# A change to a kernel

A Trainium2 kernel in raw Bass for eight cores. Each change is traced through the code before it is run; then its result is given, and at the end why.

## The inputs

From the reference program:

~~~python
kernel_name = 'mk_perceiver_d1_seqx_r2_bfb7d6'
~~~

The reference program's inputs, by name, type and shape, before any split over the cores:

~~~text
x: float32 [16, 64, 512]
ctx_768: float32 [16, 512, 384]
L0_xattn_Wq: float32 [512, 512]
L0_xattn_bq: float32 [512]
L0_xattn_Wk: float32 [384, 512]
L0_xattn_bk: float32 [512]
L0_xattn_Wv: float32 [384, 512]
L0_xattn_bv: float32 [512]
L0_xattn_Wo: float32 [512, 512]
L0_xattn_bo: float32 [512]
L0_attn_w_qkv: float32 [512, 3072]
L0_attn_w_out: float32 [1024, 512]
L0_attn_b_out: float32 [512]
L0_attn_ln_gamma: float32 [512]
L0_attn_ln_beta: float32 [512]
L0_ffn_W_fc: float32 [2048, 512]
L0_ffn_b_fc: float32 [2048]
L0_ffn_A_fc: float32 [16, 512]
L0_ffn_B_fc: float32 [2048, 16]
L0_ffn_W_proj: float32 [512, 2048]
L0_ffn_b_proj: float32 [512]
L0_ffn_A_proj: float32 [16, 2048]
L0_ffn_B_proj: float32 [512, 16]
~~~

## The kernel

This version passes the check below. Parts that the changes do not touch are left out, as marked.

~~~python
from contextlib import ExitStack
import numpy as np
import concourse.bass as bass
from concourse import mybir
from concourse.alu_op_type import AluOpType as ALU
ACT = mybir.ActivationFunctionType
F32 = mybir.dt.float32
F32R = mybir.dt.float32r
I32 = mybir.dt.int32
X, XY = mybir.AxisListType.X, mybir.AxisListType.XY
CORES = 8
P = 128
DMA = 16
BANK = 512
SBUF_FROM, SBUF_TO = 16512, 229144
B, Q, S, D, C = 2, 64, 512, 512, 384
TOK = B * Q
DC, CC, SC = D // P, C // P, S // P
HEADS, LHEADS, DH = 16, 32, 32
PAIRS = HEADS // 2
INNER = LHEADS * DH
G = INNER // P
F = 2048
FT = F // P
R = 16
LR = 32
# ... lines 27 to 31 left out
VW = DH + 1
# ... lines 33 to 36 left out
NORM_EPS = (1e-5, 1e-5, 1e-6, 1e-5)
PIECES = (4, 5, 0, 1, 2, 3)
class Arena:
    def __init__(self, nc, at, to):
        self.nc, self.at, self.to = nc, at, to
    def place(self, name, shape, dtype=F32):
        size = 4 * int(np.prod(shape[1:]))
        t = self.nc.alloc_sbuf_tensor_at(name, shape, dtype, offset=self.at)
        self.last = self.at
        self.at += -(-size // 32) * 32
        assert self.at <= self.to, (name, self.at, self.to)
        return t
    def over(self, name, shape, dtype):
        return self.nc.alloc_sbuf_tensor_at(name, shape, dtype, offset=self.last)
def perceiver(nc, a, out):
    with ExitStack() as st:
        def sem(name):
            return st.enter_context(nc.semaphore(name))
        pairs = [st.enter_context(nc.psum_tensor(f"banks{i}", [P, 2, BANK], F32)) for i in range(4)]
        keep = Arena(nc, SBUF_FROM, SBUF_TO)
        place = keep.place
# ... lines 58 to 71 stand in the diff
        ctxsum, ctxmean, uniform = place("ctxsum", [P, CC, B]), place("ctxmean", [P, CC, B]), place("uniform", [P, DC, B])
        mean_parts, both_parts = place("mean_parts", [P, CC, 2, B], F32R), place("both_parts", [2 * B, B])
        lowest = place("lowest", [P, 1])
        bounds = [place(f"bounds{i}", [P, 1]) for i in range(2)]
        rawmax = [place(f"rawmax{i}", [P, 1]) for i in range(2)]
        negmax = [place(f"negmax{i}", [P, 1]) for i in range(2)]
# ... lines 78 to 83 left out
        hscale, unscale = place("hscale", [P, 1]), place("unscale", [P, LR])
        no_use = place("no_use", [P, 1])
        aT_raw = place("aT_raw", [P, DC + FT, R])
        mid_at = keep.at
        wq, wo, wqkv = place("wq", [P, DC, D]), place("wo", [P, DC, D]), place("wqkv", [P, 6, DC, BANK])
        mid_to = keep.at
# ... lines 90 to 93 left out
        act_of = Arena(nc, rows_of.at, mid_to)
        xT_high, xT_low = act_of.place("xT_high", [P, DC, TOK], F32R), act_of.place("xT_low", [P, DC, TOK], F32R)
        h_high, h_low = act_of.place("h_high", [P, FT, TOK], F32R), act_of.place("h_low", [P, FT, TOK], F32R)
        aT, b_pj = act_of.place("aT", [P, DC, 2 * R], F32R), act_of.place("b_pj", [3 * LR, D], F32R)
        u_fc, u_pj = act_of.place("u_fc", [3 * LR, TOK], F32R), act_of.place("u_pj", [3 * LR, TOK], F32R)
        u_raw, u_rows = act_of.place("u_raw", [LR, TOK]), act_of.place("u_rows", [P, LR])
        o_rows = act_of.place("o_rows", [P, D])
        bpj_raw = act_of.over("bpj_raw", [3 * LR, D], F32)
        first_pieces = Arena(nc, mid_to - 16 * 1024, mid_to)
        assert act_of.at <= first_pieces.at
        h_rows = first_pieces.place("h_rows", [P, F])
        bfc_raw = first_pieces.over("bfc_raw", [3 * LR, F], F32)
        b_fc = first_pieces.place("b_fc", [3 * LR, F], F32R)
        ffw_at = keep.at
        wfc_raw = place("wfc_raw", [P, DC, F])
        wfc = keep.over("wfc", [P, DC, F], F32R)
        wpj_raw = place("wpj_raw", [P, FT, D + 2 * R])
        wpj = keep.over("wpj", [P, FT, D + 2 * R], F32R)
        early = Arena(nc, ffw_at, keep.at)
        wkh, wk_raw = early.place("wkh", [P, DC, CC, P], F32R), early.place("wk_raw", [P, DC, CC, P])
        wkl = early.over("wkl", [P, DC, CC, P], F32R)
        cth, ctl, ctx_raw = [], [], []
        for b in range(B):
            cth.append(early.place(f"cth{b}", [P, CC, S], F32R))
            ctx_raw.append(early.place(f"ctx_raw{b}", [P, CC, S]))
            ctl.append(early.over(f"ctl{b}", [P, CC, S], F32R))
# ... lines 120 to 122 left out
        work_at = keep.at
        work_to = SBUF_TO
        cross = Arena(nc, work_at, work_to)
        keys[0] = cross.place("keys0", [P, PAIRS, S], F32R)
        vals = [cross.place(f"vals{b}", [P, SC, HEADS, VW]) for b in range(B)]
        at = cross.place("at", [P, DC, B, Q])
        bq_rows = cross.over("bq_rows", [DC, P], F32)
        q_high, q_low = (cross.place(n, [P, PAIRS, B, 2 * Q], F32R) for n in ("q_high", "q_low"))
        probs = [cross.place(f"probs{i}", [P, S]) for i in range(2)]
        probsT = [cross.place(f"probsT{i}", [P, S]) for i in range(2)]
        wv_raw = cross.place("wv_raw", [P, CC, D])
        latent = Arena(nc, work_at, work_to)
        wout = latent.place("wout", [P, G, D])
        qkT = latent.place("qkT", [P, 2 * G, TOK])
        lvals = [latent.place(f"lvals{b}", [P, LHEADS // 2, 2, DH]) for b in range(B)]
        lprobs = latent.place("lprobs", [P, G, 4, Q])
        lprobsT = latent.place("lprobsT", [P, LHEADS // 2, TOK])
        louts = latent.place("louts", [P, G, TOK])
        y_rows = latent.place("y_rows", [P, D])
        U, S_ps, T_ps, O_ps = ([pair[:, i, :] for i in range(2)] for pair in pairs)
        lscore_banks = (pairs[0], pairs[3])
        norm_banks = (O_ps[1], T_ps[0])
        y_banks, y2_banks = (O_ps[0], T_ps[1]), (U[0], U[1])
        wk_loaded, ctx0_loaded = [sem(f"wk_loaded{i}") for i in range(3)], [sem(f"ctx0_loaded{c}") for c in range(CC)]
        ctx1_loaded, wv_loaded, x_loaded, wq_loaded, wo_loaded = (sem(n) for n in ("ctx1_loaded", "wv_loaded", "x_loaded", "wq_loaded", "wo_loaded"))
        cols_loaded, bq_loaded, rows_loaded, rows_copied = sem("cols_loaded"), sem("bq_loaded"), sem("rows_loaded"), sem("rows_copied")
        rest_loaded, rest_seen = [sem(f"rest_loaded{i}") for i in range(RING)], sem("rest_seen")
        wqkv_loaded, wout_loaded = [sem(f"wqkv_loaded{i}") for i in range(6)], sem("wout_loaded")
        wfc_loaded, wpj_loaded = [sem(f"wfc_loaded{i}") for i in range(4)], [sem(f"wpj_loaded{i}") for i in range(4)]
        lora_loaded, bfc_loaded, bpj_loaded, stored = sem("lora_loaded"), sem("bfc_loaded"), sem("bpj_loaded"), sem("stored")
        ident_ready, ones_set, consts_set = sem("ident_ready"), sem("ones_set"), sem("consts_set")
        wk_high, wk_low, ctx_high, ctx_low, wv_high, wv_low = (sem(n) for n in ("wk_high", "wk_low", "ctx_high", "ctx_low", "wv_high", "wv_low"))
        mean_ready = sem("mean_ready")
        half_seen, moments_ready, eps_added, rstd_ready, xn_ready, xn_turned, xnT_ready = sem("half_seen"), sem("moments_ready"), sem("eps_added"), sem("rstd_ready"), sem("xn_ready"), sem("xn_turned"), sem("xnT_ready")
        raw_used, q_ready, q_is_high, q_spread = sem("raw_used"), sem("q_ready"), sem("q_is_high"), sem("q_spread")
        unit_ready, k_high, k_low, v_ready = sem("unit_ready"), sem("k_high"), sem("k_low"), sem("v_ready")
        scores_ready, rawmax_ready, max_ready, exp_done, clamped = (sem(n) for n in ("scores_ready", "rawmax_ready", "max_ready", "exp_done", "clamped"))
        turned, pv_ready, sum_inverted, out_taken = (sem(n) for n in ("turned", "pv_ready", "sum_inverted", "out_taken"))
        probs_copied = sem("probs_copied")
# ... lines 162 to 171 stand in the diff
        a_high, a_low, bfc_high, bpj_high, bfc_low, bpj_low = (sem(n) for n in ("a_high", "a_low", "bfc_high", "bpj_high", "bfc_low", "bpj_low"))
        u_ready, u_step, u_packed, u_summed = (sem(n) for n in ("u_ready", "u_step", "u_packed", "u_summed"))
        xT_is_high, xT_is_low = sem("xT_is_high"), sem("xT_is_low")
        h_ready, gelu_done, h_turned, h_is_high, h_is_low = (sem(n) for n in ("h_ready", "gelu_done", "h_turned", "h_is_high", "h_is_low"))
        hscale_ready, unscale_ready, unscale_turned = sem("hscale_ready"), sem("unscale_ready"), sem("unscale_turned")
        halves_set, half_out, z_ready, o_ready = sem("halves_set"), sem("half_out"), sem("z_ready"), sem("o_ready")
# ... lines 178 to 184 left out
        WK_PARTS = slice(0, 1), slice(1, 2), slice(2, DC)
        def own(e):
            return slice(64 * e, 64 * e + 64)
        def unit_bank(w):
            return (U + S_ps)[w] if w < DC else U[w % 2]
# ... lines 190 to 196 left out
        def output_half(i):
            return slice((1 - i) * D // 2, (2 - i) * D // 2)
# ... lines 199 to 202 left out
        def latent_values(k, b, e):
            to = lvals[b][64 * e:64 * e + 64, 8 * k:8 * k + 8, e, :]
            return to, S_ps[k][64 * b:64 * b + 64, :].rearrange("p (j e d) -> p j e d", j=8, e=2)[:, :, e, :]
        def all_maxima(w):
            return (S_ps[1], S_ps[0])[w][:, 0:P]
        def octet(o):
            return lprobs[:, 4 * (o // 2):4 * (o // 2) + 4, 2 * (o % 2):2 * (o % 2) + 2, :]
        def queries(r):
            return T_ps[1][32 * r:32 * r + 32, :].rearrange("p (c b q) -> p c b q", c=DC, b=B)
# ... lines 212 to 219 left out
        def _(sp):
            for c in range(CC):
                sp.dma_start(ctx_raw[0][:, c, :], a["ctx"][:, 0, c, :]).then_inc(ctx0_loaded[c], DMA)
            sp.dma_start(wk_raw[:, WK_PARTS[1]], a["wk"][:, WK_PARTS[1]]).then_inc(wk_loaded[1], DMA)
            sp.dma_start(col_biases[:], a["col_biases"]).then_inc(cols_loaded, DMA)
            sp.dma_start(bq_rows[:], a["bq"]).then_inc(bq_loaded, DMA)
            sp.dma_start(wk_raw[:, WK_PARTS[2]], a["wk"][:, WK_PARTS[2]]).then_inc(wk_loaded[2], DMA)
# ... lines 227 to 232 stand in the diff
                    sp.wait_ge(*seen(i - RING))
                sp.dma_start(buffer(i)[:], a["rest"][:, i * REST:(i + 1) * REST]).then_inc(rest_loaded[(i + 2) % RING], DMA)
            for piece, last in zip(PIECES, (9, 9, 11, 12, 13, 13)):
                sp.wait_ge(*seen(last))
                sp.dma_start(wqkv[:, piece], a["wqkv"][:, piece]).then_inc(wqkv_loaded[piece], DMA)
                if piece == PIECES[1]:
                    sp.dma_start(wo[:], a["wo"]).then_inc(wo_loaded, DMA)
            sp.dma_start(aT_raw[:], a["aT"]).then_inc(lora_loaded, DMA)
            sp.wait_ge(unit_ready, len(UNITS))
            for i in range(4):
                sp.dma_start(wfc_raw[:, i, :], a["wfc"][:, i, :]).then_inc(wfc_loaded[i], DMA)
            sp.wait_ge(scores_ready, PAIRS)
            sp.dma_start(wout[:], a["wout"]).then_inc(wout_loaded, DMA)
            sp.wait_ge(scores_ready, B * PAIRS)
            sp.wait_ge(uniform_turned, 1)
            for i in range(4):
                sp.dma_start(wpj_raw[:, 4 * i:4 * i + 4, 0:D], a["wpj"][:, 4 * i:4 * i + 4, :]).then_inc(wpj_loaded[i], DMA)
            sp.wait_ge(piece_ready, 2)
            sp.dma_start(bfc_raw[:], a["b_fc"]).then_inc(bfc_loaded, DMA)
            sp.wait_ge(piece_ready, 6)
            sp.dma_start(bpj_raw[:], a["b_pj"]).then_inc(bpj_loaded, DMA)
            for i in range(2):
                sp.wait_ge(o_ready, i + 1)
                cols = output_half(i)
                sp.dma_start(out[:, cols], o_rows[:, cols]).then_inc(stored, DMA)
            sp.wait_ge(stored, 2 * DMA)
        @block.gpsimd
        def _(pool):
            pool.memset(ident[:], 0.0).then_inc(ident_ready, 1)
            pool.wait_ge(ident_ready, 1)
            pool.affine_select(out=ident[:], in_=ident[:], compare_op=ALU.not_equal, fill=1.0, base=0,
                               pattern=[[-1, P]], channel_multiplier=1).then_inc(ident_ready, 1)
            pool.memset(q_high[:].bitcast(F32), 0.0).then_inc(consts_set, 1)
            pool.memset(q_low[:].bitcast(F32), 0.0).then_inc(consts_set, 1)
            pool.memset(power[:], -0.5).then_inc(consts_set, 1)
# ... lines 268 to 273 stand in the diff
                pool.tensor_tensor(rstd[:], variance[:], power[:], ALU.pow).then_inc(rstd_ready, 1)
            invert_deviation(0)
            invert_deviation(1)
            pool.wait_ge(xn_ready, 4)
            pool.wait_ge(pv_ready, B * PAIRS)
            for b in range(B):
                pool.memset(lvals[b][:], 0.0).then_inc(lvals_zeroed, 1)
            pool.wait_ge(rows_copied, 2)
            pool.tensor_tensor(resid[:], resid[:], beta_rows[:], ALU.add).then_inc(beta_added, 1)
            def lnormalise(o):
                pool.wait_ge(lsum_inverted, o + 1)
                pool.tensor_tensor(octet(o), octet(o), rowsum[o % 2][:].unsqueeze(3).to_broadcast((P, 4, 2, Q)), ALU.mult).then_inc(lnormed, 1)
            def fc_whole(i):
                pool.wait_ge(fc_rounded, 2 * i + 2)
                pool.tensor_scalar(wfc[:, i, :], wfc_raw[:, i, :], -MAGIC, 1.0, ALU.add, ALU.mult).then_inc(fc_ready, 1)
# ... lines 289 to 299 left out
            rows = slice(2 * LR, 3 * LR)
            pool.tensor_tensor(b_pj[rows], bpj_raw[rows], b_pj[rows].bitcast(F32), ALU.subtract).then_inc(bpj_low, 1)
        @block.scalar
        def _(act):
            def unit(w):
# ... lines 305 to 309 left out
                else:
                    act.copy(vals[b][:, u, :, 0:DH], unit_bank(w)[:].rearrange("p (h d) -> p h d", h=HEADS)).then_inc(v_ready, 1)
            def take_norm(k):
                for half in range(2):
                    act.wait_ge(xn_turned, 2 * k + half + 1)
                    act.copy(xnT[:, 2 * half:2 * half + 2, :], turned_norm(half)).then_inc(xnT_ready, 1)
            def exponentials(n):
# ... lines 317 to 320 left out
                act.activation(probs[n % 2][:], S_ps[n % 2][:], ACT.Exp, bias=negmax[n % 2][:],
                               accum_out=nansum[:, n:n + 1]).then_inc(exp_done, 1)
            def high_keys_weights(part):
                act.wait_ge(wk_loaded[part], DMA)
                act.copy(wkh[:, WK_PARTS[part]], wk_raw[:, WK_PARTS[part]]).then_inc(wk_high, 1)
            def first_high_context(c):
                act.wait_ge(ctx0_loaded[c], DMA)
                act.activation(cth[0][:, c, :], ctx_raw[0][:, c, :], ACT.Copy, accum_out=ctxsum[:, c, 0:1]).then_inc(ctx_high, 1)
            def high_context(c):
                act.wait_ge(ctx1_loaded, DMA)
                act.activation(cth[1][:, c, :], ctx_raw[1][:, c, :], ACT.Copy, accum_out=ctxsum[:, c, 1:2]).then_inc(ctx_high, 1)
# ... lines 332 to 334 left out
            act.dma_start(resid[:], a["x"]).then_inc(x_loaded, DMA)
# ... lines 336 to 347 left out
            act.copy(wvh[:], wv_raw[:]).then_inc(wv_high, 1)
# ... lines 349 to 356 left out
            for r in (2, 3):
                act.copy(high_queries(r, r ^ 2), high_queries(r, r).bitcast(F32)).then_inc(q_is_high, 1)
            unit(4)
            def copy_turned(n):
# ... lines 361 to 363 left out
                act.copy(probsT[n % 2][:], T_ps[n % 2][:]).then_inc(probs_copied, 1)
            high_context(1)
            unit(5)
            for n in range(B * PAIRS):
                exponentials(n)
                if n in BESIDE:
                    unit(BESIDE[n])
                if n >= 1:
# ... lines 372 to 377 stand in the diff
            take_norm(1)
            act.wait_ge(rows_spread, 2)
            act.copy(beta_rows[:], U[1][:]).then_inc(rows_copied, 1)
            def piece(k):
                act.wait_ge(piece_ready, k + 1)
                i = (0, 2, 1, 3)[k]
                act.copy(qkT[:, 4 * i:4 * i + 4, :], by_chunk((S_ps + T_ps)[k][:])).then_inc(piece_copied, 1)
            def values(k):
                act.wait_ge(piece_ready, 5 + k)
                act.wait_ge(lvals_zeroed, B)
                for b, e in ((0, 0), (0, 1), (1, 0), (1, 1)):
                    to, bank = latent_values(k, b, e)
                    act.copy(to, bank).then_inc(lvals_ready, 1)
# ... lines 391 to 394 left out
            def copy_lturned(o):
                act.wait_ge(lturned, o + 1)
                act.copy(lprobsT[:, 4 * o:4 * o + 4, :], by_chunk(T_ps[o % 2][:])).then_inc(lturned_copied, 1)
            def take_louts(half):
                act.wait_ge(lpv_ready, half + 1)
                act.copy(louts[:, 4 * half:4 * half + 4, :], by_chunk(S_ps[half][:])).then_inc(louts_ready, 1)
            def fc_round(i, halves=(0, 1)):
                cols = slice(halves[0] * F // 2, (halves[-1] + 1) * F // 2)
                act.activation(wfc_raw[:, i, cols], wfc_raw[:, i, cols], ACT.Copy, scale=winv[:, 0:1], bias=MAGIC).then_inc(fc_rounded, len(halves))
# ... lines 404 to 460 left out
        def _(dve):
            def half_statistics(src, half):
                dve.bn_stats(stats[:, half, :], src).then_inc(half_seen, 1)
            def moments_of_halves(k):
                dve.wait_ge(half_seen, 2 * k + 2)
                dve.bn_aggr(moments[:], stats[:]).then_inc(moments_ready, 1)
                dve.wait_ge(moments_ready, k + 1)
                dve.tensor_scalar(variance[:], moments[:, 1:2], NORM_EPS[k], None, ALU.add).then_inc(eps_added, 1)
            def normalise():
                for half in range(2):
                    cols = slice(half * D // 2, (half + 1) * D // 2)
                    dve.tensor_scalar(xn[:, cols], resid[:, cols], moments[:, 0:1], rstd[:], ALU.subtract, ALU.mult).then_inc(xn_ready, 1)
            def low(dst, raw, high, done):
                dve.tensor_tensor(dst, raw, high.bitcast(F32), ALU.subtract).then_inc(done, 1)
# ... lines 475 to 517 left out
            low(wvl[:], wv_raw[:], wvh[:], wv_low)
# ... lines 519 to 525 left out
            def maximum(n):
                dve.wait_ge(scores_ready, n + 1)
                dve.tensor_reduce(rawmax[n % 2][:], S_ps[n % 2][:], X, ALU.max, negate=True).then_inc(rawmax_ready, 1)
# ... lines 529 to 535 left out
            def take_outputs(g):
# ... lines 537 to 541 left out
                dst = outs[:, b, half * P:(half + 1) * P].rearrange("p (h e) -> p h e", h=4)
                dve.tensor_tensor(dst, o[:, :, 0:DH], rsum[:].unsqueeze(2).to_broadcast((P, 4, DH)), ALU.mult).then_inc(out_taken, 1)
            def bias_outputs(g):
                b, half = g // 2, g % 2
                chunks = slice(2 * half, 2 * half + 2)
                dve.wait_ge(outs_turned, g + 1)
                dve.tensor_tensor(at[:, chunks, b, :], U[1 - b][:, half * P:(half + 1) * P].rearrange("p (k q) -> p k q", k=2),
# ... lines 549 to 555 stand in the diff
            low_keys_weights(0)
            for r in range(4):
                split_queries(r, 1)
            for n in range(N):
                if n + 1 < N:
                    maximum(n + 1)
# ... lines 562 to 570 left out
                if n == 0:
                    for c in range(CC):
                        dve.wait_ge(ctx_high, CC + c + 1)
                        low(ctl[1][:, c, :], ctx_raw[1][:, c, :], cth[1][:, c, :], ctx_low)
                if n == 4:
                    dve.tensor_scalar(ctxmean[:], ctxsum[:], 1.0 / S, None, ALU.mult).then_inc(mean_ready, 1)
                    dve.wait_ge(mean_ready, 1)
                    dve.tensor_copy(mean_parts[:, :, 0, :], ctxmean[:]).then_inc(mean_ready, 1)
                    dve.wait_ge(mean_ready, 2)
                    low(mean_parts[:, :, 1, :], ctxmean[:], mean_parts[:, :, 0, :], mean_ready)
                    dve.wait_ge(ident_ready, 2)
# ... lines 582 to 587 stand in the diff
                if n == 14:
                    bias_outputs(0)
                    bias_outputs(1)
                    dve.wait_ge(uniform_turned, 1)
                    dve.tensor_tensor(uniform[:], U[0][:, DC * Q:DC * Q + DC * B].rearrange("p (k b) -> p k b", k=DC), bv.unsqueeze(2).to_broadcast((P, DC, B)), ALU.add).then_inc(uniform_ready, 1)
            dve.wait_ge(exp_done, N)
            dve.wait_ge(rest_seen, RESTS // 2)
            dve.tensor_tensor(isnan[:], nansum[:], nansum[:], ALU.not_equal).then_inc(nan_step, 1)
            dve.wait_ge(nan_step, 1)
            dve.tensor_reduce(anynan[:], isnan[:], X, ALU.max).then_inc(nan_step, 1)
            bias_outputs(2)
            dve.wait_ge(nan_summed, 1)
            dve.wait_ge(uniform_ready, 1)
            dve.wait_ge(at_biased, 3)
            choose(slice(0, 2), slice(0, 2))
            choose(slice(2, 4), slice(0, 1))
# ... lines 604 to 606 left out
            choose(slice(2, 4), slice(1, 2))
            for half in range(2):
                cols = slice(half * D // 2, (half + 1) * D // 2)
                dve.wait_ge(y_ready, half + 1)
                dve.tensor_tensor(resid[:, cols], y_banks[half][:, 0:D // 2], resid[:, cols], ALU.add).then_inc(x_ready, 1)
                dve.wait_ge(x_ready, half + 1)
                half_statistics(resid[:, cols], half)
            moments_of_halves(1)
            dve.wait_ge(rstd_ready, 2)
            normalise()
            def lmaximum(o):
# ... lines 618 to 621 left out
                dve.tensor_tensor(octet(o).rearrange("p g r k -> p r g k"), s, rowmax[o % 2][:].unsqueeze(3).to_broadcast((P, 2, 4, Q)), ALU.subtract).then_inc(shifted, 1)
            def lsum(o):
# ... lines 624 to 626 left out
                dve.tensor_reduce(rowsum[o % 2][:], octet(o), X, ALU.add).then_inc(lsum_ready, 1)
# ... lines 628 to 634 left out
            def fc_last_whole():
                dve.wait_ge(fc_rounded, 8)
                dve.tensor_scalar(wfc[:, 3, :], wfc_raw[:, 3, :], MAGIC, None, ALU.subtract).then_inc(fc_last_ready, 1)
            def pj_whole(i):
                dve.wait_ge(pj_rounded, i + 1)
                dve.tensor_scalar(wpj[:, 4 * i:4 * i + 4, 0:D], wpj_raw[:, 4 * i:4 * i + 4, 0:D], MAGIC, None, ALU.subtract).then_inc(pj_ready, 1)
            def pj_part(i):
                part_max(1, i, wpj_raw[:, 4 * i:4 * i + 4, 0:D], wpj_loaded[i], XY)
            def whole_max(w):
# ... lines 644 to 646 left out
                dve.tensor_scalar(spread_max[:], ident[:], wmax[:, w:w + 1], None, ALU.mult).then_inc(max_spread, 1)
            def scales(w):
# ... lines 649 to 651 left out
                dve.tensor_scalar(wscale[:, w:w + 1], allmax[:, w:w + 1], 1.0 / QMAX, None, ALU.mult).then_inc(scale_step, 1)
# ... lines 653 to 655 left out
                dve.tensor_scalar(wtwice[:, w:w + 1], winv[:, w:w + 1], LORA, None, ALU.mult).then_inc(scale_step, 1)
            def low_rows(k):
                dve.wait_ge(bfc_high, k + 1)
                rows, cols = slice(2 * LR, 3 * LR), slice(k * F // 2, (k + 1) * F // 2)
                low(b_fc[rows, cols], bfc_raw[rows, cols], b_fc[rows, cols], bfc_low)
# ... lines 661 to 670 left out
            lsum(2)
            lsum(3)
            for i in range(3):
                pj_part(i)
            dve.wait_ge(a_high, 2)
            low(aT[:, :, R:2 * R], aT_raw[:, 0:DC], aT[:, :, 0:R], a_low)
# ... lines 677 to 682 stand in the diff
            latent_statistics(0)
            scales(1)
            latent_statistics(1)
            moments_of_halves(2)
            dve.wait_ge(rows_copied, 1)
            for half in range(2):
                cols = slice(half * D // 2, (half + 1) * D // 2)
                dve.scalar_tensor_tensor(y_rows[:, cols], y2_banks[half][:, 0:D // 2], moments[:, 0:1], gamma_rows[:, cols], ALU.subtract, ALU.mult).then_inc(y2_step, 1)
# ... lines 691 to 705 stand in the diff
            dve.wait_ge(rstd_ready, 4)
            dve.tensor_scalar(hscale[:], rstd[:], wscale[:, 0:1], None, ALU.mult).then_inc(hscale_ready, 1)
            dve.tensor_scalar(unscale[:], variance[:].to_broadcast((P, LR)), rstd[:], winv[:, 0:1], ALU.mult, ALU.mult).then_inc(unscale_ready, 1)
            def pack(w, u, bank, rows):
                dve.wait_ge(u_ready, w + 1)
                dve.wait_ge(u_step, 3 * w + 1)
                dve.tensor_scalar(u_raw[0:rows, :], bank[0:rows, 0:TOK], wtwice[0:rows, w:w + 1], None, ALU.mult).then_inc(u_step, 1)
                dve.wait_ge(u_step, 3 * w + 2)
                dve.tensor_copy(u[0:LR, :], u_raw[:]).then_inc(u_step, 1)
                dve.tensor_copy(u[2 * LR:3 * LR, :], u_raw[:]).then_inc(u_packed, 1)
                dve.wait_ge(u_step, 3 * w + 3)
                low(u[LR:2 * LR, :], u_raw[:], u[0:LR, :], u_packed)
            low_rows(0)
            dve.wait_ge(unscale_turned, 1)
            dve.tensor_copy(u_raw[:], T_ps[1][0:LR, 0:TOK]).then_inc(u_step, 1)
            dve.memset(u_rows[:, R:LR], 1.0 / LORA).then_inc(halves_set, 1)
# ... lines 722 to 726 left out
            for k in range(4):
# ... lines 728 to 730 left out
                low(h_low[:, 4 * k:4 * k + 4, :], by_chunk((T_ps + U)[k][:]), h_high[:, 4 * k:4 * k + 4, :], h_is_low)
            dve.wait_ge(u_summed, 1)
            dve.wait_ge(u_packed, 2)
            dve.tensor_reduce(u_rows[:, 0:R], O_ps[0][:, D // 2:D // 2 + 2 * R].rearrange("p (i r) -> p r i", i=2), X, ALU.add).then_inc(u_step, 1)
            dve.wait_ge(bpj_low, 1)
            dve.scalar_tensor_tensor(o_rows[:, output_half(0)], O_ps[0][:, 0:D // 2], wscale[:, 1:2], resid[:, output_half(0)], ALU.mult, ALU.add).then_inc(half_out, 1)
            pack(1, u_pj, S_ps[0], LR)
            dve.wait_ge(half_out, 1)
            for i in range(2):
                cols = output_half(i)
                dve.wait_ge(z_ready, i + 1)
                dve.scalar_tensor_tensor(o_rows[:, cols], (S_ps[1], O_ps[1])[i][:, 0:D // 2], wscale[:, 1:2], (o_rows, resid)[i][:, cols], ALU.mult, ALU.add).then_inc(o_ready, 1)
        @block.tensor
        def _(pe):
            def unit(w):
# ... lines 746 to 752 left out
                else:
                    cols = slice(u * P, (u + 1) * P)
# ... lines 755 to 761 left out
                for k, (l, r) in enumerate(ops):
# ... lines 763 to 768 left out
                    mm = pe.matmul(unit_bank(w)[:], l, r, start=(k == 0), stop=(k == len(ops) - 1))
                mm.then_inc(unit_ready, 1)
            def turn_norm(k):
                for half in range(2):
                    pe.wait_ge(xn_ready, 2 * k + half + 1)
                    for c in range(2):
                        at_c = (2 * half + c) * P
                        mm = pe.transpose(norm_banks[half][:, c * P:(c + 1) * P], xn[:, at_c:at_c + P], ident[:])
                    mm.then_inc(xn_turned, 1)
            def keep_warm(times, bank=S_ps[1]):
                for _ in range(times):
                    pe.matmul(bank[:, 0:P], ones[:], ones[:], start=True, stop=True)
# ... lines 781 to 794 left out
            for m in range(DC):
                for c in range(DC):
                    mm = pe.matmul(T_ps[1][:, m * P:(m + 1) * P], wq[:, c, m * P:(m + 1) * P], xnT[:, c, :], start=False, stop=(m == DC - 1 and c == DC - 1))
# ... lines 798 to 814 left out
            def turn_probs(n):
# ... lines 816 to 818 left out
                for c in range(SC):
                    mm = pe.transpose(T_ps[n % 2][:, c * P:(c + 1) * P], probs[n % 2][:, c * P:(c + 1) * P], ident[:])
                mm.then_inc(turned, 1)
            def weighted_values(n):
                b, j, g = n // PAIRS, n % PAIRS, n // 4
                pe.wait_ge(probs_copied, n + 1)
                pe.wait_ge(v_ready, 4 * b + 4)
                if j % 4 == 0 and g >= 2:
                    pe.wait_ge(out_taken, g - 1)
                for c in range(SC):
                    for e in range(2):
                        head = vals[b][:, c].rearrange("p (g e j) d -> p g j e d", g=2, e=2)[:, j // 4, j % 4, e]
                        mm = pe.matmul(O_ps[g % 2][own(e), (j % 4) * VW:(j % 4 + 1) * VW], probsT[n % 2][:, c * P + e * Q:c * P + (e + 1) * Q], head,
                                       start=(c == 0), stop=(c == SC - 1))
                mm.then_inc(pv_ready, 1)
            def turn_outputs(g):
                b, half = g // 2, g % 2
                pe.wait_ge(out_taken, g + 1)
                pe.transpose(U[1 - b][:, half * P:(half + 1) * P], outs[:, b, half * P:(half + 1) * P], ident[:]).then_inc(outs_turned, 1)
            def uniform_values(c):
                pe.wait_ge(mean_ready, 4)
                pe.wait_ge(*used_up(len(UNITS) - 2))
                for wv in (wvh, wvl):
                    mm = pe.matmul(U[0][0:2 * B, :], mean_parts[:, c].rearrange("p i b -> p (i b)"), wv[:, c, :], start=(c == 0 and wv is wvh), stop=(c == CC - 1 and wv is wvl))
                if c == CC - 1:
                    mm.then_inc(uniform_summed, 1)
            def turn_uniform():
                pe.wait_ge(uniform_copied, 1)
                for k in range(DC):
                    mm = pe.matmul(U[0][:, DC * Q + k * B:DC * Q + (k + 1) * B], uniform_rows[:, k * P:(k + 1) * P], both_parts[:], start=True, stop=True)
                mm.then_inc(uniform_turned, 1)
            def project_attention(half, chunks):
                for k in chunks:
                    mm = pe.matmul(y_banks[half][:, 0:D // 2], at[:, k].rearrange("p b q -> p (b q)"), wo[:, k, half * D // 2:(half + 1) * D // 2], start=False, stop=(k == DC - 1))
                    if k == DC - 1:
                        mm.then_inc(y_ready, 1)
            N = B * PAIRS
            scores(0)
            unit(5)
            for n in range(N):
                if n + 1 < N:
# ... lines 860 to 864 left out
                if n >= 2:
                    weighted_values(n - 2)
                if n == 11:
                    for c in range(CC):
                        uniform_values(c)
                if n == 13:
                    pe.wait_ge(*used_up(len(UNITS) - 1))
                    turn_outputs(0)
# ... lines 873 to 891 stand in the diff
            turn_outputs(3)
            project_attention(1, range(0, 2))
# ... lines 894 to 901 stand in the diff
            def piece(k):
                pe.wait_ge(wqkv_loaded[PIECES[k]], DMA)
                for m in range(4):
                    for c in range(DC):
                        if k == 0 and m == 0 and c % 2 == 0:
                            pe.wait_ge(xnT_ready, 2 + c // 2 + 1)
                        mm = pe.matmul((S_ps + T_ps)[k][:, m * P:(m + 1) * P], wqkv[:, PIECES[k], c, m * P:(m + 1) * P], xnT[:, c, :], start=(c == 0), stop=(c == DC - 1))
                    if m == 3:
                        mm.then_inc(piece_ready, 1)
            def values(k, beside=None):
                pe.wait_ge(wqkv_loaded[PIECES[4 + k]], DMA)
                pe.wait_ge(piece_copied, k + 1)
                for c in range(DC):
                    mm = pe.matmul(S_ps[k][:], xnT[:, c, :], wqkv[:, PIECES[4 + k], c, :], start=(c == 0), stop=(c == DC - 1))
                    if c == DC - 1:
                        mm.then_inc(piece_ready, 1)
                    if beside is not None and c == 1:
                        lscores(beside)
            def lscores(half):
# ... lines 921 to 926 left out
                for pair in range(2):
                    for g in range(4 * half, 4 * half + 4):
                        for i in range(2):
                            rows = slice(32 * (2 * pair + i), 32 * (2 * pair + i) + 32)
                            for b in range(B):
                                toks = slice(b * Q, (b + 1) * Q)
                                mm = pe.matmul(lscore_banks[pair][64 * b:64 * b + 64, i, g * Q:(g + 1) * Q], qkT[rows, g, toks], qkT[rows, G + g, toks], start=True, stop=True)
                    mm.then_inc(lscores_ready, 1)
            def turn_maxima(w):
                pe.wait_ge(max_spread, w + 1)
                pe.matmul(all_maxima(w), ones[:], spread_max[:], start=True, stop=True).then_inc(allmax_turned, 1)
            def turn_lprobs(o):
# ... lines 939 to 941 left out
                for i in range(4):
                    mm = pe.transpose(T_ps[o % 2][:, i * P:(i + 1) * P], octet(o)[:, i].rearrange("p r k -> p (r k)"), ident[:])
                mm.then_inc(lturned, 1)
            def lweighted(k):
                pe.wait_ge(lturned_copied, 2 * k + 2)
                pe.wait_ge(lvals_ready, 4 * k + 4)
                for i in range(4):
                    for b in range(B):
                        for o in (2 * k, 2 * k + 1):
                            pair = (4 * (4 * k + i) + 2 * (o % 2)) // 2
                            dst = S_ps[k][64 * (o % 2):64 * (o % 2) + 64, i * TOK + b * Q:i * TOK + (b + 1) * Q]
                            mm = pe.matmul(dst, lvals[b][:, pair].rearrange("p e d -> p (e d)"), lprobsT[:, 4 * o + i, b * Q:(b + 1) * Q], start=True, stop=True)
                mm.then_inc(lpv_ready, 1)
            def project_latents(chunks, halves=(0, 1)):
                for half in halves:
                    cols = slice(half * D // 2, (half + 1) * D // 2)
# ... lines 958 to 964 stand in the diff
                        if g % 4 == 0:
                            pe.wait_ge(louts_ready, g // 4 + 1)
                        if half == 1 and g == G - 2:
                            turn_maxima(1)
                        mm = pe.matmul(y2_banks[half][:, 0:D // 2], louts[:, g, :], wout[:, g, cols], start=False, stop=(g == G - 1))
                        if g == G - 1:
                            mm.then_inc(y2_ready, 1)
# ... lines 972 to 988 left out
            keep_warm(17)
            turn_norm(2)
            keep_warm(2)
            def hidden(k):
                for n, part, in_parts in ((0, xT_high, xT_is_high), (1, xT_low, xT_is_low)):
                    for c in range(DC):
                        if k == 2 and c == 0 and n == 0:
                            pe.wait_ge(allmax_ready, 2)
                        if k == 0 and c < 3:
                            pe.wait_ge(fc_ready, c + 1)
                        if k == 0 and c == 3:
                            pe.wait_ge(fc_last_ready, 1)
                        if k == 0:
                            pe.wait_ge(in_parts, c // 2 + 1)
                        pe.matmul((U + S_ps)[k][:], part[:, c, :], wfc[:, c, k * BANK:(k + 1) * BANK], start=(c == 0 and n == 0), stop=False)
            def add_lora(k):
# ... lines 1005 to 1007 left out
                pe.matmul((U + S_ps)[k][:], u_fc[:], b_fc[:, k * BANK:(k + 1) * BANK], start=False, stop=True).then_inc(h_ready, 1)
            def turn_hidden(k):
                pe.wait_ge(gelu_done, k + 1)
                for i in range(4):
                    f = 4 * k + i
                    mm = pe.transpose((T_ps + U)[k][:, i * P:(i + 1) * P], h_rows[:, f * P:(f + 1) * P], ident[:])
                mm.then_inc(h_turned, 1)
            def project(k, half, chunks=range(4)):
                cols = slice(D // 2, D + 2 * R) if half == 0 else slice(0, D // 2)
                pe.wait_ge(pj_ready, k + 1)
                pe.wait_ge(h_is_low, k + 1)
                for f in (4 * k + i for i in chunks):
                    for n, part in enumerate((h_high, h_low)):
                        mm = pe.matmul(O_ps[half][:, 0:cols.stop - cols.start], part[:, f, :], wpj[:, f, cols], start=(f == 0 and n == 0), stop=(half == 0 and f == FT - 1 and n == 1))
                if half == 0 and f == FT - 1:
                    mm.then_inc(u_summed, 1)
            def output_lora(half):
# ... lines 1025 to 1041 stand in the diff
            add_lora(3)
            turn_hidden(1)
            project(0, 0)
            turn_hidden(2)
            project(1, 0)
            turn_hidden(3)
            project(2, 0)
# ... lines 1049 to 1053 left out
            pe.transpose(S_ps[0][0:LR, 0:TOK], u_rows[:], ident[:]).then_inc(u_ready, 1)
# ... lines 1055 to 1061 left out
SHAPES = {
# ... lines 1063 to 1065 left out
    "aT": (P, DC + FT, R), "b_fc": (3 * LR, F), "b_pj": (3 * LR, D),
}
def chunks(w):
    return np.ascontiguousarray(w.reshape(-1, P, w.shape[1]).transpose(1, 0, 2))
def by_unit(w):
    return np.ascontiguousarray(w.reshape(CC, P, DC, P).transpose(1, 2, 0, 3))
def by_pair_group(v):
    return v.reshape(2, 4, 2, DH, *v.shape[1:]).swapaxes(1, 2).reshape(v.shape)
# ... lines 1074 to 1078 left out
def three_times(rows):
    padded = np.zeros((3, LR, rows.shape[1]), rows.dtype)
    padded[:, :len(rows)] = rows
    return padded.reshape(3 * LR, -1)
# ... lines 1083 to 1119 left out
~~~

## The check

Each version is built for the chip and then run in the instruction-level simulator with its race detector on. The run must end, and the outputs must be finite and agree with the reference within bounds. A version can fail by a data race, a semaphore race, a deadlock, NaN or inf, wrong values, a read of memory that it has not written, or a refusal by the build. The simulator fills memory that was never written with NaN and refuses most reads of bytes that still belong to an earlier tile.

## Change 1, to the kernel above

~~~diff
--- before.py
+++ after.py
@@ -58,14 +58,18 @@
         resid = place("resid", [P, D])
         ident = place("ident", [P, P])
         ones = place("ones", [P, P])
+        ones_r = keep.over("ones_r", [P, P], F32R)
         xn = place("xn", [P, D])
         outs = keep.over("outs", [P, B, D // 2], F32)
         xnT = place("xnT", [P, DC, TOK])
         row_biases = place("row_biases", [P, D])
-        bout_row, bo_row, gamma_row, beta_row = (row_biases[LR * i:LR * i + 1, :] for i in range(4))
+        rows_low = keep.over("rows_low", [P, D], F32R)
+        rows_high = place("rows_high", [P, D], F32R)
+        BOUT, BO, GAMMA, BETA = range(4)
         col_biases = place("col_biases", [P, 3, DC])
         bk, bv = (col_biases[:, i, :] for i in (1, 2))
         variance, power = place("variance", [P, 1]), place("power", [P, 1])
+        row_sum, row_mean, square_sum = (place(n, [P, 1]) for n in ("row_sum", "row_mean", "square_sum"))
         stats, moments, rstd = place("stats", [P, 2, 6]), place("moments", [P, 2]), place("rstd", [P, 1])
         nansum = place("nansum", [P, NANS])
         isnan, anynan = place("isnan", [P, NANS]), place("anynan", [P, 1])
@@ -162,10 +166,11 @@
         nan_step, nan_summed = sem("nan_step"), sem("nan_summed")
         uniform_summed, uniform_copied, uniform_turned, uniform_ready, outs_turned, at_biased, at_ready = (sem(n) for n in ("uniform_summed", "uniform_copied", "uniform_turned", "uniform_ready", "outs_turned", "at_biased", "at_ready"))
         y_ready, x_ready, beta_added, rows_spread = sem("y_ready"), sem("x_ready"), sem("beta_added"), sem("rows_spread")
+        rows_zeroed, rows_are_high, rows_are_low = (sem(n) for n in ("rows_zeroed", "rows_are_high", "rows_are_low"))
         piece_ready, piece_copied, lvals_zeroed, lvals_ready = (sem(n) for n in ("piece_ready", "piece_copied", "lvals_zeroed", "lvals_ready"))
         lscores_ready, lmax_ready, shifted, lexp_done = (sem(n) for n in ("lscores_ready", "lmax_ready", "shifted", "lexp_done"))
         lsum_ready, lsum_inverted, lnormed, lturned, lturned_copied, lpv_ready, louts_ready = (sem(n) for n in ("lsum_ready", "lsum_inverted", "lnormed", "lturned", "lturned_copied", "lpv_ready", "louts_ready"))
-        y2_ready, y2_step = sem("y2_ready"), sem("y2_step")
+        y2_ready, y2_step, mean2_ready, squared = sem("y2_ready"), sem("y2_step"), sem("mean2_ready"), sem("squared")
         part_seen, wmax_ready, max_spread, allmax_turned, allmax_ready, scale_step = (sem(n) for n in ("part_seen", "wmax_ready", "max_spread", "allmax_turned", "allmax_ready", "scale_step"))
         fc_rounded, fc_ready, pj_ready = sem("fc_rounded"), sem("fc_ready"), sem("pj_ready")
         fc_last_ready, pj_rounded = sem("fc_last_ready"), sem("pj_rounded")
@@ -227,6 +232,7 @@
             sp.dma_start(wq[:], a["wq"]).then_inc(wq_loaded, DMA)
             sp.dma_start(wv_raw[:], a["wv"]).then_inc(wv_loaded, DMA)
             sp.dma_start(ctx_raw[1][:], a["ctx"][:, 1]).then_inc(ctx1_loaded, DMA)
+            sp.wait_ge(rows_zeroed, 1)
             sp.dma_start(row_biases[0:P:LR, :], a["rows"]).then_inc(rows_loaded, DMA)
             for i in range(RESTS):
                 if i >= RING:
@@ -268,6 +274,7 @@
             pool.memset(lowest[:], -CLAMP).then_inc(consts_set, 1)
             for b in range(B):
                 pool.memset(vals[b][:, :, :, DH:VW], 1.0).then_inc(consts_set, 1)
+            pool.memset(row_biases[:], 0.0).then_inc(rows_zeroed, 1)
             pool.wait_ge(consts_set, 6)
             def invert_deviation(k):
                 pool.wait_ge(eps_added, k + 1)
@@ -372,6 +379,9 @@
                     copy_turned(n - 1)
                 if n == 0:
                     high_context(2)
+                if n == 11:
+                    act.wait_ge(rows_loaded, DMA)
+                    act.copy(rows_high[:], row_biases[:]).then_inc(rows_are_high, 1)
             copy_turned(B * PAIRS - 1)
             act.wait_ge(rows_spread, 1)
             act.copy(gamma_rows[:], U[0][:]).then_inc(rows_copied, 1)
@@ -549,7 +559,7 @@
                                   bv[:, chunks].unsqueeze(2).to_broadcast((P, 2, Q)), ALU.add).then_inc(at_biased, 1)
             def choose(chunks, batches):
                 shape = (P, chunks.stop - chunks.start, batches.stop - batches.start, Q)
-                dve.copy_predicated(at[:, chunks, batches], T_ps[0][:, 0:1].bitcast(I32).unsqueeze(1).unsqueeze(2).to_broadcast(shape),
+                dve.copy_predicated(at[:, chunks, batches], S_ps[0][:, 0:1].bitcast(I32).unsqueeze(1).unsqueeze(2).to_broadcast(shape),
                                     uniform[:, chunks, batches].unsqueeze(3).to_broadcast(shape)).then_inc(at_ready, 1)
             N = B * PAIRS
             maximum(0)
@@ -582,6 +592,9 @@
                     dve.tensor_tensor(both_parts[:], ident[0:2 * B, 0:B], ident[0:2 * B, B:2 * B], ALU.add).then_inc(mean_ready, 1)
                 if n % 4 == 2 and n > 4:
                     take_outputs(n // 4 - 1)
+                if n == 12:
+                    dve.wait_ge(rows_are_high, 1)
+                    low(rows_low[:], row_biases[:], rows_high[:], rows_are_low)
                 if n == 13:
                     dve.wait_ge(uniform_summed, 1)
                     dve.tensor_copy(uniform_rows[:], U[0][0:2 * B, :]).then_inc(uniform_copied, 1)
@@ -677,6 +690,7 @@
             low(wpj[:, :, D + R:D + 2 * R], aT_raw[:, DC:], wpj[:, :, D:D + R], a_low)
             pj_part(3)
             whole_max(1)
+            fc_last_whole()
             def latent_statistics(half):
                 dve.wait_ge(y2_ready, half + 1)
                 half_statistics(y2_banks[half][:, 0:D // 2], half)
@@ -691,15 +705,17 @@
             dve.wait_ge(y2_step, 2)
             dve.wait_ge(rstd_ready, 3)
             dve.wait_ge(beta_added, 1)
-            dve.scalar_tensor_tensor(resid[:], y_rows[:], rstd[:], resid[:], ALU.mult, ALU.add).then_inc(x_ready, 1)
+            dve.scalar_tensor_tensor(resid[:], y_rows[:], rstd[:], resid[:], ALU.mult, ALU.add, accum_out=row_sum[:]).then_inc(x_ready, 1)
             dve.wait_ge(x_ready, 3)
-            for half in range(2):
-                half_statistics(resid[:, half * D // 2:(half + 1) * D // 2], half)
-            moments_of_halves(3)
+            dve.tensor_scalar(row_mean[:], row_sum[:], 1.0 / D, None, ALU.mult).then_inc(mean2_ready, 1)
+            dve.wait_ge(mean2_ready, 1)
             for half in range(2):
                 cols = slice(half * D // 2, (half + 1) * D // 2)
-                dve.tensor_scalar(xn[:, cols], resid[:, cols], moments[:, 0:1], None, ALU.subtract).then_inc(xn_ready, 1)
-            fc_last_whole()
+                dve.tensor_scalar(xn[:, cols], resid[:, cols], row_mean[:], None, ALU.subtract).then_inc(xn_ready, 1)
+            dve.wait_ge(xn_ready, 6)
+            dve.scalar_tensor_tensor(y_rows[:], xn[:], 1.0, xn[:], ALU.mult, ALU.mult, accum_out=square_sum[:]).then_inc(squared, 1)
+            dve.wait_ge(squared, 1)
+            dve.tensor_scalar(variance[:], square_sum[:], 1.0 / D, NORM_EPS[3], ALU.mult, ALU.add).then_inc(eps_added, 1)
             for half in range(2):
                 dve.wait_ge(xT_is_high, half + 1)
                 low(xT_low[:, 2 * half:2 * half + 2, :], turned_norm(half), xT_high[:, 2 * half:2 * half + 2, :], xT_is_low)
@@ -873,19 +889,21 @@
                     turn_outputs(1)
                 if n == 14:
                     turn_uniform()
-            def add_bias(half):
-                pe.matmul(y_banks[half][:, 0:D // 2], ones[LR:LR + 1, :], bo_row[:, half * D // 2:(half + 1) * D // 2], start=True, stop=False)
-            keep_warm(2, S_ps[0])
+            def spread_row(i, to, cols, stop):
+                row = slice(LR * i, LR * i + 1)
+                for n, part in enumerate((rows_high, rows_low)):
+                    mm = pe.matmul(to, ones_r[row, :], part[row, cols], start=(n == 0), stop=(stop and n == 1))
+                return mm
             turn_probs(N - 1)
-            weighted_values(N - 2)
+            pe.wait_ge(nan_step, 2)
+            pe.matmul(S_ps[0][:, 0:1], ones[:], anynan[:], start=True, stop=True).then_inc(nan_summed, 1)
             pe.wait_ge(uniform_ready, 1)
             turn_outputs(2)
-            pe.wait_ge(rows_loaded, DMA)
-            add_bias(0)
-            pe.wait_ge(nan_step, 2)
-            pe.matmul(T_ps[0][:, 0:1], ones[:], anynan[:], start=True, stop=True).then_inc(nan_summed, 1)
+            weighted_values(N - 2)
+            pe.wait_ge(rows_are_low, 1)
+            spread_row(BO, y_banks[0][:, 0:D // 2], slice(0, D // 2), False)
             weighted_values(N - 1)
-            add_bias(1)
+            spread_row(BO, y_banks[1][:, 0:D // 2], slice(D // 2, D), False)
             pe.wait_ge(wo_loaded, DMA)
             pe.wait_ge(at_ready, 2)
             project_attention(0, range(0, 2))
@@ -894,8 +912,8 @@
             pe.wait_ge(at_ready, 3)
             project_attention(0, range(2, 4))
             project_attention(1, range(2, 4))
-            for i, row in enumerate((gamma_row, beta_row)):
-                pe.matmul(U[i][:], ones[LR * (2 + i):LR * (2 + i) + 1, :], row, start=True, stop=True).then_inc(rows_spread, 1)
+            for i, row in enumerate((GAMMA, BETA)):
+                spread_row(row, U[i][:], slice(0, D), True).then_inc(rows_spread, 1)
             keep_warm(4)
             turn_norm(1)
             keep_warm(2)
@@ -958,7 +976,7 @@
                     for g in chunks:
                         if g == 0:
                             pe.wait_ge(shifted, 4)
-                            pe.matmul(y2_banks[half][:, 0:D // 2], ones[0:1, :], bout_row[:, cols], start=True, stop=False)
+                            spread_row(BOUT, y2_banks[half][:, 0:D // 2], cols, False)
                             pe.wait_ge(wout_loaded, DMA)
                             if half == 0:
                                 keep_warm(4, O_ps[0])
@@ -1025,17 +1043,17 @@
                 bank = (S_ps[1], O_ps[1])[half]
                 pe.matmul(bank[:, 0:D // 2], u_pj[:], b_pj[:, output_half(half)], start=(half == 0), stop=True).then_inc(z_ready, 1)
             hidden(0)
-            pe.wait_ge(unscale_ready, 1)
-            pe.transpose(T_ps[1][0:LR, 0:TOK], unscale[:], ident[:]).then_inc(unscale_turned, 1)
             pe.wait_ge(a_low, 2)
             parts = [(aT[:, c, 0:R], x[:, c, :]) for x in (xT_high, xT_low) for c in range(DC)] + [(aT[:, c, R:2 * R], xT_high[:, c, :]) for c in range(DC)]
             for n, (low_rank, x) in enumerate(parts):
                 mm = pe.matmul(O_ps[0][0:R, 0:TOK], low_rank, x, start=(n == 0), stop=(n == len(parts) - 1))
             mm.then_inc(u_ready, 1)
             hidden(1)
+            pe.wait_ge(unscale_ready, 1)
+            pe.transpose(T_ps[1][0:LR, 0:TOK], unscale[:], ident[:]).then_inc(unscale_turned, 1)
+            hidden(2)
             add_lora(0)
             add_lora(1)
-            hidden(2)
             add_lora(2)
             turn_hidden(0)
             hidden(3)
~~~

### Trace

**Step 1. The hunks.**
- Buffers: `ones_r` (F32R over `ones`), `rows_low` (F32R over `row_biases`), `rows_high` (2048 bytes per partition), and three `[P, 1]` columns at 32 bytes each. The row slices become indices 0 to 3.
- Semaphores: `rows_zeroed`, `rows_are_high`, `rows_are_low`, `mean2_ready`, `squared`.
- SP waits for `rows_zeroed` before the row DMA; Pool zeroes `row_biases`.
- ACT at n == 11 writes `rows_high`; DVE at n == 12 writes `rows_low`.
- `choose` reads its NaN flag from `S_ps[0]` instead of `T_ps[0]`; PE's tail after the pair loop is reordered.
- Bias rows go through `spread_row`, two F32R matmuls each.
- The last norm uses `accum_out` sums instead of `bn_stats`; `fc_last_whole()` moves up.
- The `unscale` transpose moves after `hidden(1)`, and `hidden(2)` moves before `add_lora(0)`.

**Step 2. Aliases and space.** `over` uses `self.last`. `ones_r` directly follows `place("ones")`, and `rows_low` directly follows `place("row_biases")`, so both land on the named buffer. Growth is 2048 + 96 = 2144 bytes. The total cannot be formed, because several placements are left out.

**Step 3. Who writes each new operand.** The DMA fills only partitions 0, 32, 64 and 96. ACT copies all 128, so would 124 be unwritten? `pool.memset(row_biases[:], 0.0).then_inc(rows_zeroed, 1)` covers them, and SP's wait puts the DMA after it. ACT waits for `rows_loaded` at 16, the full count for one DMA. DVE waits for `rows_are_high` before writing `rows_low` over `row_biases`, so ACT's read has ended. The subtraction is elementwise at identical addresses.

`ones_r` is never written under its own name. Its bytes are those of `ones`, already read by PE; the line that sets `ones` is left out. The value 1.0 is exact in a rounded format. `q_high` also has words last written through an F32 view, so an F32 writer behind an F32R operand is already present here. The printed lines show no refusal.

**Step 4. Could the new waits form a cycle?** SP waits on Pool's memset, and before it Pool waits only for its own `ident_ready`. ACT at n = 11 has issued exponentials 0 to 11 and `copy_turned(10)`, then needs a DMA queued before all the `rest` loads. DVE at n = 12 has issued `maximum(13)` and needs ACT to have finished trip 11. Trip 11 needs `maximum(11)`, issued by DVE in trip 10, and the turn of probabilities 10. Nothing in DVE's trip 12 feeds it.

**Step 5. PE's tail.** After `turn_probs(15)`, PE waits for `nan_step` at 2. DVE reaches that after `exp_done` 16, `rest_seen` and its loop. Could the loop need `weighted_values(14)`, now issued later? The last `take_outputs` in it is n = 14, giving g = 2, which covers pairs 8 to 11. PE's trip 15 has issued weighted values up to 13. `pv_ready` above 14 is needed by Pool's wait for 16 and by g = 3, both later. `uniform_ready` comes at DVE's n = 14 from `turn_uniform`, issued in PE's n = 14. The `rest_seen` producers are left out. The visible dependencies do not close a cycle.

**Step 6. `S_ps[0]` as flag bank.** Its last scores are n = 14. DVE waits for `exp_done` 16 before the NaN steps, so ACT has read 14 and 15, and DVE's own maximum is earlier in its strict FIFO. PE's `nan_step` wait then orders its write. `choose` waits for `nan_summed`. The next PE write is `piece(0)`, which waits for `xnT_ready` 3; that needs `normalise()`, behind every `choose` in DVE's queue. The `keep_warm` calls between use `S_ps[1]`, another bank.

**Step 7. `spread_row` banks.** For `O_ps[0]`, the g = 2 values were taken before `turn_outputs(2)` passes `out_taken` 3. For `T_ps[1]`, `weighted_values(15)` waits for `probs_copied` 16, so ACT has read it. The high row has start=True and the low row start=False on the same columns. By the Trainium skill's PSUM page, start clears the bits of that bank and later writes add where the bit is set, so high, low and projections sum. Gamma and beta go to `U` after `at_ready` 3; there stop falls on the second matmul, whose handle carries the increment. Slices at partitions 0, 32, 64, 96 match between both operands. High plus low keeps most of fp32's precision.

**Step 8. The norm.** `x_ready` is 2 from the halves and 3 from the fused add, which the wait matches. `row_mean` follows through `mean2_ready`. `xn_ready` goes 4 to 6, and the square waits for 6. `eps_added` was 3 from three `moments_of_halves` calls; the new `variance` makes 4, which `invert_deviation(3)` needs. Pool's earlier `variance` read ended before `rstd_ready` 3. `y_rows` is free after `x_ready` 3. Mean of squared deviations plus `NORM_EPS[3]` is the same population formula.

Is `accum_out` a sum when op1 is `mult`? The Trainium skill does not say which operation it applies to this instruction. For the first use op1 is add, so both readings agree. For the second, a product would give wrong values; the name `square_sum` alone proves nothing. This stays open.

**Step 9. `fc_last_whole()` earlier.** It needs `fc_rounded` 8 before `latent_statistics(0)` and `scales(1)`. If ACT rounded block 3 only after something behind those, DVE would hang. `fc_round` needs `winv[:, 0:1]`, from `scales(0)`, not `scales(1)`. ACT's order there is left out, so no cycle can be shown.

**Step 10. The hidden part.** `hidden(0)`, the low-rank group and `hidden(1)` do not need the transpose. DVE waits for `unscale_turned` after `low_rows(0)`; PE supplies it after `hidden(1)` before any wait on packing. `hidden(2)` writes `S_ps[0]` after `allmax_ready` 2. Later `turn_hidden(1)` writes `T_ps[1]`; it follows `add_lora`, whose waits are left out, but `gelu_done` depends on it, and packing follows DVE's copy out of `T_ps[1]`.

**Step 11. Weighing.** No fault follows from printed lines. The riskiest new access is the NaN flag in `S_ps[0]`, closed by `dve.wait_ge(exp_done, N)` together with `pe.wait_ge(nan_step, 2)`. Remaining doubts are the accumulator's operation, ACT's hidden order for block 3, and the space. The forecast is a pass.

Verdict before the run: it passes the check (chance of passing: 73 in 100).

### Result

The version was refused by the build.

~~~text
AssertionError: SBUF tensor wv_raw_153 at offset=224128 size=6144 overflows SBUF (230272 > 229376)
  line 1135, in kernel: perceiver(nc, args, out)
  line 137, in perceiver: wv_raw = cross.place("wv_raw", [P, CC, D])
  line 44, in place: t = self.nc.alloc_sbuf_tensor_at(name, shape, dtype, offset=self.at)
~~~

## Trying a fix

The message says `wv_raw` starts at 224128 and its 6144 bytes end at 230272, past SBUF's 229376; the arena's own `SBUF_TO` is 229144, so 1128 bytes must go. Change 1 adds 2144 bytes to `keep`: 2048 for `rows_high`, 96 for three columns. `work_at` follows `keep`, so before the change `wv_raw` ended at 228128, with 1016 spare. Steps 2 and 11 left this total open. The columns alone fit; `rows_high` sets off the fault. A repair needs 2048 bytes whose owner is dead from pair 11 until both `BOUT` matmuls. `wv_raw` serves: its printed readers are the `wvh` copy and the `wvl` subtraction, and `latent`, 55296 bytes against `cross`'s 66048, stops 4608 below it. ACT's overwrite must come after `wv_low`.

~~~diff
--- before.py
+++ after.py
@@ -65,5 +65,4 @@
         row_biases = place("row_biases", [P, D])
         rows_low = keep.over("rows_low", [P, D], F32R)
-        rows_high = place("rows_high", [P, D], F32R)
         BOUT, BO, GAMMA, BETA = range(4)
         col_biases = place("col_biases", [P, 3, DC])
@@ -136,4 +135,5 @@
         probsT = [cross.place(f"probsT{i}", [P, S]) for i in range(2)]
         wv_raw = cross.place("wv_raw", [P, CC, D])
+        rows_high = cross.over("rows_high", [P, D], F32R)
         latent = Arena(nc, work_at, work_to)
         wout = latent.place("wout", [P, G, D])
@@ -381,4 +381,5 @@
                     high_context(2)
                 if n == 11:
+                    act.wait_ge(wv_low, 1)
                     act.wait_ge(rows_loaded, DMA)
                     act.copy(rows_high[:], row_biases[:]).then_inc(rows_are_high, 1)
~~~

`cross` now ends at 228224, 920 below `SBUF_TO`, and `latent` at 217472, clear of `rows_high` at 222080 to 224128. The `wv_low` wait orders the copy after DVE's read, which DVE issues before its pair loop, so no cycle arises. A left-out user of `wv_raw`'s bytes is an unlikely risk. More weight lies on faults the overflow hid: `ones_r` as an F32R operand, `accum_out`, and the position of `fc_last_whole()`. Chance of passing: 77 in 100.

The patched version read memory that it had not written, or went out of bounds.

~~~text
RuntimeError: Attempt to read data for sbuf tensor ones_r_52 (id: 9) accessed memory that's potentially conflicting with
  - ones_51 (line 44, 
~~~

### A second try, on top of the first

The first fault is gone: the version now builds and runs, and a fault that the overflow hid shows. The message, cut after `(line 44,`, refuses a read of `ones_r_52` because its bytes conflict with `ones_51`. Change 1 lays `ones_r` over `ones` by `keep.over`, yet no printed line writes `ones_r`; `spread_row` reads it first, so the bytes still belong to `ones`. Step 3 took the shared bytes as enough, but `q_high`'s F32 view is a bitcast of one tensor, not a second tensor. The other new overlays, `rows_low` and `rows_high`, are written before they are read. PE goes on reading `ones`, so a repair needs separate bytes for `ones_r`, written in F32R before PE's `rows_are_low` wait. DVE can make 1.0 from `ident`, whose `ident_ready` wait it passed at n == 4.

~~~diff
--- before.py
+++ after.py
@@ -59,5 +59,5 @@
         ident = place("ident", [P, P])
         ones = place("ones", [P, P])
-        ones_r = keep.over("ones_r", [P, P], F32R)
+        ones_r = place("ones_r", [P, P], F32R)
         xn = place("xn", [P, D])
         outs = keep.over("outs", [P, B, D // 2], F32)
@@ -597,4 +597,5 @@
                     dve.wait_ge(rows_are_high, 1)
                     low(rows_low[:], row_biases[:], rows_high[:], rows_are_low)
+                    dve.tensor_scalar(ones_r[:], ident[:], 0.0, 1.0, ALU.mult, ALU.add).then_inc(rows_are_low, 1)
                 if n == 13:
                     dve.wait_ge(uniform_summed, 1)
@@ -902,5 +903,5 @@
             turn_outputs(2)
             weighted_values(N - 2)
-            pe.wait_ge(rows_are_low, 1)
+            pe.wait_ge(rows_are_low, 2)
             spread_row(BO, y_banks[0][:, 0:D // 2], slice(0, D // 2), False)
             weighted_values(N - 1)
~~~

`ones_r` has its own 512 bytes and a writer. `cross` then ends at 228736, still 408 below `SBUF_TO`. Both increments of `rows_are_low` come from DVE at n == 12, and PE's single wait for 2 covers all later `spread_row` calls. DVE gains no wait, so no cycle is added. Remaining risk lies in what the refused read hid: the `accum_out` sums, the earlier `fc_last_whole()` and the moved `unscale` transpose. Chance of passing: 80 in 100.

The patched version passed the check.

The pass confirms both repairs together; it was not run on a chip. The first patch cures the overflow. The second, which spends 512 bytes and one DVE operation, only quiets the check: the bytes of `ones` already held 1.0, which F32R holds exactly, so the matmuls read the same values from the shared bytes. "A repair needs 2048 bytes whose owner is dead" is too strict: any placement that takes at least 1128 bytes off the end of `cross` without overwriting live data would do. "a repair needs separate bytes for `ones_r`" is false: one tensor with a bitcast view, as with `q_high`, would also give the bytes one owner. The `wv_low` wait may add more order than needed. The first forecast guessed that no left-out line uses `wv_raw`'s bytes.

## Why change 1 failed

Two rules decide the case. Arenas stack: `work_at = keep.at` makes every byte added to `keep` lift all of `cross`, and `place` allocates before its own assert, so the allocator objects first. The margin under `SBUF_TO` protected the passing kernel.

The check also ties bytes to the tensor that wrote them. `over` makes a second tensor at the same offset, and most reads through it are refused while the bytes still belong to the first. Before the change the matmuls read `ones` under the name it was written by, and a printed overlay such as `wfc` is written under its own name before it is read. A `bitcast` view stays within one tensor and is not refused, as `q_high` shows.

On a chip. The build refuses this version, so no program exists and nothing reaches a chip.

The trace in hindsight. Step 2 stopped short on space: "The total cannot be formed, because several placements are left out." The growth of 2144 bytes is right and the exact total is indeed out of reach, but a lower bound was never added up, and that alone decides the case.

From `SBUF_FROM` 16512, the six placements from `resid` through `row_biases` take 9216, `wq`, `wo` and `wqkv` 65536, `aT_raw` 1280, `wfc_raw` and `wpj_raw` 67584: 160128. The `cross` arena through `wv_raw` adds 66048, and `rows_high` 2048: 228224. The small printed tensors, rounded to 32 bytes and with `NANS` at least 16, add 1120: 229344. That exceeds `SBUF_TO` 229144 by 200 before any unseen placement, so missing lines could only make it worse.

Step 3 missed the second fault. It saw that "`ones_r` is never written under its own name", then excused this by `q_high`, which is one tensor seen through a bitcast and not two tensors on the same bytes.

Step 11's "No fault follows from printed lines" is therefore false twice over. It listed space as a remaining doubt yet still forecast a pass, and it named the NaN flag in `S_ps[0]` as the riskiest access. The patched version keeps that flag, the `accum_out` sums, the earlier `fc_last_whole()` and the moved transpose, and passed with them, which bears out a sum for the accumulator that step 8 left open.

To carry over. When a change adds a row-sized buffer to an arena that others are stacked behind, add up the printed placements as a lower bound, with the 32-byte rounding, and compare it with the limit even if some lines are missing. For each tensor laid over another, find the write under its own name that precedes its first read; a bitcast of one tensor is no precedent for two.
